# Two adaptive-norm layers: time-mix, quantized FFN, three-branch attention, recurrent FFN

A Trainium2 kernel in Tile, and a series of changes to it. Each change is traced through the code, then its result is given.

The kernel keeps eight sequences of 512 tokens resident in `xs` and adds four sublayers to it in turn: a time-mix scan, a block-quantized matmul, an attention with three branches, and a gated recurrent stage. PE does the matmuls and transposes into PSUM, VectorE and ScalarE evacuate and compute, and GpSimd takes SBUF-only elementwise work. In the attention phase each sequence `b` runs four head groups. Each group's 32 items go through `score` and `weigh`, with `score` written `AHEAD` items in front, and the results accumulate in `out_ps`. Pools give each tag a fixed number of slots, and the semaphores that order writers, readers and slot reuse are generated from the tile accesses.

## The inputs

The reference program's inputs, by name, type and shape:

~~~text
L0_attn_x: float32 [8, 512, 128]
L0_attn_w: float32 [128]
L0_attn_u: float32 [128]
L0_attn_time_mix_k: float32 [1, 1, 128]
L0_attn_time_mix_v: float32 [1, 1, 128]
L0_attn_time_mix_r: float32 [1, 1, 128]
L0_attn_Wk: float32 [128, 128]
L0_attn_Wv: float32 [128, 128]
L0_attn_Wr: float32 [128, 128]
L0_attn_Wo: float32 [128, 128]
L0_ffn_weight: float32 [128, 128]
L0_ffn_bias: float32 [128]
L0_c: float32 [8, 128]
L0_wmod: float32 [128, 768]
L1_attn_w_cq: float32 [128, 96]
L1_attn_g_qnorm: float32 [96]
L1_attn_w_dq_nope: float32 [96, 512]
L1_attn_w_dq_rope: float32 [96, 1024]
L1_attn_w_ckv: float32 [128, 32]
L1_attn_g_kvnorm: float32 [32]
L1_attn_w_dk_nope: float32 [32, 512]
L1_attn_w_dv: float32 [32, 512]
L1_attn_w_krope: float32 [128, 64]
L1_attn_w_imp: float32 [128, 1]
L1_attn_w_selk: float32 [128, 1536]
L1_attn_w_selv: float32 [128, 512]
L1_attn_w_wink: float32 [128, 1536]
L1_attn_w_winv: float32 [128, 512]
L1_attn_w_gate: float32 [128, 3]
L1_attn_w_proj: float32 [512, 128]
L1_ffn_wf: float32 [128, 128]
L1_ffn_uf: float32 [128, 128]
L1_ffn_bf: float32 [128]
L1_ffn_wi: float32 [128, 128]
L1_ffn_ui: float32 [128, 128]
L1_ffn_bi: float32 [128]
L1_ffn_wc: float32 [128, 128]
L1_ffn_uc: float32 [128, 128]
L1_ffn_bc: float32 [128]
L1_ffn_wo: float32 [128, 128]
L1_ffn_uo: float32 [128, 128]
L1_ffn_bo: float32 [128]
L1_ffn_in_c: float32 [128]
L1_c: float32 [8, 128]
L1_wmod: float32 [128, 768]
~~~

## The kernel

This version passes the check below.

~~~python
import math
from contextlib import ExitStack
import numpy as np
import concourse.bass as bass
import concourse.tile as tile
from concourse import mybir
from concourse.masks import make_identity
from concourse._compat import with_exitstack
FP = mybir.dt.float32
BF = mybir.dt.bfloat16
U32 = mybir.dt.uint32
AF = mybir.ActivationFunctionType
ALU = mybir.AluOpType
AX = mybir.AxisListType
PSUM = bass.MemoryType.PSUM
B, T, D = 8, 512, 128
NC = T // 128
H, NOPE, ROPE, VD = 16, 32, 64, 32
HD = NOPE + ROPE
HALF = ROPE // 2
HG = 4
NG = H // HG
QL, KVL = 96, 32
KEEP = 32
LN_EPS = 1e-5
RMS_EPS = 1e-6
NEG = -3.0e38
AHEAD = 3
A_COLS = [("cT0", 8), ("cT1", 8), ("tmk", 1), ("tmv", 1), ("tmr", 1), ("w", 1), ("u", 1), ("fbias", 1),
          ("wmod0", 768), ("wkT", 128), ("wvT", 128), ("wrT", 128), ("woT", 128), ("fw", 128), ("wmod1", 768)]
B_COLS = [("wc", 128), ("wd", 1536), ("g", 1), ("wkr", 64), ("wimp", 1), ("wgate", 3), ("wselk", 1536),
          ("wselv", 512), ("wwink", 1536), ("wwinv", 512), ("wproj", 512),
          ("cos", NC * HALF), ("sin", NC * HALF), ("ranks", KEEP)]
C_COLS = [("wfT", 128), ("ufT", 128), ("wiT", 128), ("uiT", 128), ("wcT", 128), ("ucT", 128), ("woT", 128),
          ("uoT", 128), ("bf", 1), ("bi", 1), ("bc", 1), ("bo", 1), ("inc", 1)]
def _width(cols):
    return sum(n for _, n in cols)
def _views(t, cols):
    out, at = {}, 0
    for name, n in cols:
        out[name] = t[:, at : at + n]
        at += n
    return out
@with_exitstack
def adaln_kernel(ctx: ExitStack, tc: tile.TileContext, x, pa, pb, pc, out, dbg=None):
    nc = tc.nc
    V, S, G, PE = nc.vector, nc.scalar, nc.gpsimd, nc.tensor
    const = ctx.enter_context(tc.tile_pool(name="const", bufs=1))
    small = ctx.enter_context(tc.tile_pool(name="small", bufs=2))
    xs = const.tile([128, B, NC, D], FP, name="xs")
    l0 = ctx.enter_context(ExitStack())
    l0c = l0.enter_context(tc.tile_pool(name="l0const", bufs=1))
    wa = l0c.tile([128, _width(A_COLS)], FP, name="wa")
    wb = const.tile([128, _width(B_COLS)], FP, name="wb")
    nc.scalar.dma_start(out=wa, in_=pa)
    for b in range(B):
        nc.sync.dma_start(out=xs[:, b, :, :], in_=x[b].rearrange("(c p) d -> p c d", p=128))
    nc.gpsimd.dma_start(out=wb, in_=pb)
    WA, WB = _views(wa, A_COLS), _views(wb, B_COLS)
    ident = const.tile([128, 128], FP, name="ident")
    make_identity(nc, ident)
    def rsqrt(dst, v, n, key):
        sd = small.tile([128, n], FP, name=f"sd_{key}", tag=f"sd{n}")
        S.activation(sd, v, AF.Sqrt)
        V.reciprocal(dst, sd)
        t = small.tile([128, n], FP, name=f"nt_{key}", tag=f"nt{n}")
        V.tensor_tensor(t, dst, dst, ALU.mult)
        V.tensor_tensor(t, t, v, ALU.mult)
        V.tensor_scalar(t, t, -0.5, 1.5, ALU.mult, ALU.add)
        V.tensor_tensor(dst, dst, t, ALU.mult)
    def ln_stats(pool, key):
        n = B * NC
        st = pool.tile([128, n, 6], FP, name=f"st_{key}", tag="st")
        mv = pool.tile([128, n, 2], FP, name=f"mv_{key}", tag="mv")
        xf = xs.rearrange("p b c d -> p (b c) d")
        for i in range(n):
            V.bn_stats(st[:, i, :], xf[:, i, :])
            V.bn_aggr(mv[:, i, :], st[:, i, :])
        ve = pool.tile([128, n], FP, name=f"ve_{key}", tag="ve")
        V.tensor_scalar(ve, mv[:, :, 1], LN_EPS, None, ALU.add)
        rs = pool.tile([128, n], FP, name=f"rs_{key}", tag="rs")
        rsqrt(rs, ve, n, key)
        return mv, rs
    def normed(dst, stats, b):
        mv, rs = stats
        for c in range(NC):
            i = b * NC + c
            V.tensor_scalar(dst[:, c, :], xs[:, b, c, :], mv[:, i, 0:1], rs[:, i : i + 1], ALU.subtract, ALU.mult)
    def transposed(ps, src):
        for c in range(NC):
            PE.transpose(ps[:, c * 128 : (c + 1) * 128], src[:, c, :], ident)
    def add_residual(oT, ps, b):
        for c in range(NC):
            PE.transpose(ps[:, c * 128 : (c + 1) * 128], oT[:, c * 128 : (c + 1) * 128], ident)
        xb = xs[:, b, :, :].rearrange("p c d -> p (c d)")
        V.tensor_tensor(xb, ps, xb, ALU.add)
    def dump(i):
        if dbg is not None:
            for b in range(B):
                nc.sync.dma_start(out=dbg[i, b].rearrange("(c p) d -> p c d", p=128), in_=xs[:, b, :, :])
    mods = []
    cbc = l0c.tile([128, B, 256], FP, name="cbc")
    with tc.tile_pool(name="modp", bufs=1) as mp, tc.tile_pool(name="modps", bufs=2, space=PSUM) as mps:
        sil = []
        for l in range(2):
            c_in = WA[f"cT{l}"]
            sg = mp.tile([128, B], FP, name=f"sg{l}")
            S.activation(sg, c_in, AF.Sigmoid)
            si = mp.tile([128, B], FP, name=f"si{l}")
            V.tensor_tensor(si, sg, c_in, ALU.mult)
            sil.append(si)
        for l in range(2):
            ps = mps.tile([128, 6, B], FP, name=f"modps{l}", tag="modps")
            for j in range(6):
                PE.matmul(ps[:, j, :], lhsT=WA[f"wmod{l}"][:, j * 128 : (j + 1) * 128], rhs=sil[l], start=True, stop=True)
            m = const.tile([128, 6, B], FP, name=f"mod{l}")
            V.tensor_copy(m, ps)
            for j in (1, 4):
                V.tensor_scalar(m[:, j, :], m[:, j, :], 1.0, None, ALU.add)
            for j in (2, 5):
                sgn = mp.tile([128, B], FP, name=f"sgn{l}{j}")
                V.tensor_scalar(sgn, m[:, j, :], 0.0, 2.0, ALU.is_ge, ALU.mult)
                mag = mp.tile([128, B], FP, name=f"mag{l}{j}")
                V.scalar_tensor_tensor(mag, m[:, j, :], -1.0, m[:, j, :], ALU.mult, ALU.max)
                V.tensor_scalar(mag, mag, 0.25, None, ALU.max)
                V.scalar_tensor_tensor(m[:, j, :], sgn, -1.0, mag, ALU.add, ALU.mult)
            mods.append(m)
        sbc = mp.tile([128, B, 128], FP, name="sbc")
        G.tensor_copy(sbc, sil[0].unsqueeze(2).to_broadcast([128, B, 128]))
        for b in range(B):
            ps = mps.tile([128, 256], FP, name=f"cbps{b}", tag="cbps")
            PE.matmul(ps, lhsT=sbc[:, b, :], rhs=WA["wmod0"][:, 384:640], start=True, stop=True)
            S.copy(cbc[:, b, :], ps)
        V.tensor_scalar(cbc[:, :, 128:256], cbc[:, :, 128:256], 1.0, None, ALU.add)
    mod0, mod1 = mods
    with tc.tile_pool(name="l0a1", bufs=1) as p1, tc.tile_pool(name="l0a", bufs=2) as pl, tc.tile_pool(
        name="l0aps", bufs=2, space=PSUM
    ) as pp:
        wmix = {}
        for n, m in (("wkT", "tmk"), ("wvT", "tmv"), ("wrT", "tmr")):
            om = p1.tile([128, 1], FP, name=f"om_{m}")
            V.tensor_scalar(om, WA[m], -1.0, 1.0, ALU.mult, ALU.add)
            w1 = p1.tile([128, 128], FP, name=f"{n}1")
            V.tensor_scalar(w1, WA[n], WA[m], None, ALU.mult)
            w2 = p1.tile([128, 128], FP, name=f"{n}2")
            V.tensor_scalar(w2, WA[n], om, None, ALU.mult)
            wmix[n] = (w1, w2)
        wn = p1.tile([128, 1], FP, name="wn")
        S.activation(wn, WA["w"], AF.Exp)
        V.tensor_scalar(wn, wn, -1.0, None, ALU.mult)
        nu = p1.tile([128, 1], FP, name="nu")
        V.tensor_scalar(nu, WA["u"], -1.0, None, ALU.mult)
        stats = ln_stats(p1, "l0a")
        for b in range(B):
            xn = pl.tile([128, NC, D], FP, name=f"xn0_{b}", tag="xn")
            normed(xn, stats, b)
            tp = pp.tile([128, T], FP, name=f"tp0_{b}", tag="tp")
            transposed(tp, xn)
            hT = pl.tile([128, T + 1], FP, name=f"h0_{b}", tag="hT")
            G.memset(hT[:, 0:1], 0.0)
            S.activation(hT[:, 1:], tp, AF.Identity, bias=mod0[:, 0, b : b + 1], scale=mod0[:, 1, b : b + 1])
            kvr = []
            for n in ("wkT", "wvT", "wrT"):
                ps = pp.tile([128, T], FP, name=f"{n}_{b}", tag=n)
                PE.matmul(ps, lhsT=wmix[n][0], rhs=hT[:, 1:], start=True, stop=False)
                PE.matmul(ps, lhsT=wmix[n][1], rhs=hT[:, 0:T], start=False, stop=True)
                kvr.append(ps)
            k, v, r = kvr
            mx = pl.tile([128, T + 1], FP, name=f"mx_{b}", tag="mx")
            aa = pl.tile([128, T + 1], FP, name=f"aa_{b}", tag="aa")
            bb = pl.tile([128, T + 1], FP, name=f"bb_{b}", tag="bb")
            G.memset(mx[:, 0:1], -1e38)
            G.memset(aa[:, 0:1], 0.0)
            G.memset(bb[:, 0:1], 0.0)
            V.tensor_tensor_scan(mx[:, 1:], wn.to_broadcast([128, T]), k, -1e38, ALU.add, ALU.max)
            d1 = pl.tile([128, T], FP, name=f"d1_{b}", tag="d1")
            G.tensor_tensor(d1, mx[:, 0:T], mx[:, 1:], ALU.subtract)
            d2 = pl.tile([128, T], FP, name=f"d2_{b}", tag="d2")
            V.tensor_tensor(d2, k, mx[:, 1:], ALU.subtract)
            q = pl.tile([128, T], FP, name=f"q_{b}", tag="q")
            V.tensor_tensor(q, k, mx[:, 0:T], ALU.subtract)
            S.activation(d1, d1, AF.Exp, bias=wn)
            S.activation(d2, d2, AF.Exp)
            e1 = pl.tile([128, T], FP, name=f"e1_{b}", tag="e1")
            S.activation(e1, q, AF.Relu, bias=WA["u"])
            S.activation(e1, e1, AF.Exp, scale=-1.0)
            e2 = pl.tile([128, T], FP, name=f"e2_{b}", tag="e2")
            S.activation(e2, q, AF.Relu, bias=nu, scale=-1.0)
            S.activation(e2, e2, AF.Exp, scale=-1.0)
            er = pl.tile([128, T], FP, name=f"er_{b}", tag="er")
            S.activation(er, r, AF.Exp, scale=-1.0)
            ev = pl.tile([128, T], FP, name=f"ev_{b}", tag="ev")
            V.tensor_tensor(ev, v, d2, ALU.mult)
            V.tensor_tensor_scan(aa[:, 1:], d1, ev, 0.0, ALU.mult, ALU.add)
            V.tensor_tensor_scan(bb[:, 1:], d1, d2, 0.0, ALU.mult, ALU.add)
            num = pl.tile([128, T], FP, name=f"num_{b}", tag="num")
            V.tensor_tensor(num, v, e2, ALU.mult)
            G.tensor_tensor(aa[:, 0:T], aa[:, 0:T], e1, ALU.mult)
            G.tensor_tensor(num, num, aa[:, 0:T], ALU.add)
            den = pl.tile([128, T], FP, name=f"den_{b}", tag="den")
            V.tensor_tensor(den, bb[:, 0:T], e1, ALU.mult)
            V.tensor_tensor(den, den, e2, ALU.add)
            V.scalar_tensor_tensor(den, er, 1.0, den, ALU.add, ALU.mult)
            V.reciprocal(den, den)
            V.tensor_tensor(num, num, den, ALU.mult)
            ops = pp.tile([128, T], FP, name=f"o0_{b}", tag="tp")
            PE.matmul(ops, lhsT=WA["woT"], rhs=num, start=True, stop=True)
            oT = pl.tile([128, T], FP, name=f"oT0_{b}", tag="oT")
            S.activation(oT, ops, AF.Identity, scale=mod0[:, 2, b : b + 1], bias=0.0)
            rp = pp.tile([128, T], FP, name=f"rp0_{b}", tag="tp")
            add_residual(oT, rp, b)
    dump(0)
    def mx_quantize(dst, src, nb, pool, key):
        am = pool.tile([128, nb], FP, name=f"am_{key}", tag="am")
        V.tensor_reduce(am, src, AX.X, ALU.max, apply_absolute_value=True)
        sc = pool.tile([128, nb], FP, name=f"sc_{key}", tag="sc")
        V.tensor_scalar(sc, am, 1.0 / 7.5, 1e-30, ALU.mult, ALU.max)
        rc = pool.tile([128, nb], FP, name=f"rc_{key}", tag="rc")
        V.reciprocal(rc, sc)
        z = pool.tile([128, nb, 32], FP, name=f"z_{key}", tag="z")
        V.tensor_tensor(z, src, rc.unsqueeze(2).to_broadcast([128, nb, 32]), ALU.mult)
        e = pool.tile([128, nb, 32], FP, name=f"e_{key}", tag="e")
        V.tensor_scalar(e.bitcast(U32), z.bitcast(U32), 0x7F800000, None, ALU.bitwise_and)
        m1 = pool.tile([128, nb, 32], FP, name=f"m1_{key}", tag="m1")
        V.tensor_scalar(m1, e, 1.0, 1.5 * 2.0**20, ALU.max, ALU.mult)
        m2 = pool.tile([128, nb, 32], FP, name=f"m2_{key}", tag="m2")
        V.tensor_scalar(m2, e, 1.0, 1.5 * 2.0**20 + 0.125, ALU.max, ALU.mult)
        q1 = pool.tile([128, nb, 32], FP, name=f"q1_{key}", tag="q1")
        V.tensor_tensor(q1, z, m1, ALU.add)
        V.tensor_tensor(q1, q1, m1, ALU.subtract)
        q2 = pool.tile([128, nb, 32], FP, name=f"q2_{key}", tag="q2")
        G.tensor_tensor(q2, z, m2, ALU.add)
        G.tensor_tensor(q2, q2, m2, ALU.subtract)
        V.tensor_tensor(q1, q1, q2, ALU.min)
        V.tensor_tensor(dst, q1, sc.unsqueeze(2).to_broadcast([128, nb, 32]), ALU.mult)
    with tc.tile_pool(name="l0f1", bufs=1) as p1, tc.tile_pool(name="l0f", bufs=2) as pl, tc.tile_pool(
        name="l0fps", bufs=2, space=PSUM
    ) as pp:
        wq = p1.tile([128, 4, 32], FP, name="wq")
        mx_quantize(wq, WA["fw"].rearrange("p (n k) -> p n k", k=32), 4, p1, "w")
        wps = pp.tile([128, 128], FP, name="wps", tag="tp")
        PE.transpose(wps, wq.rearrange("p n k -> p (n k)"), ident)
        wqT = p1.tile([128, 128], FP, name="wqT")
        S.copy(wqT, wps)
        gbias = p1.tile([128, B], FP, name="gbias")
        V.tensor_scalar(gbias, mod0[:, 5, :], WA["fbias"], None, ALU.mult)
        stats = ln_stats(p1, "l0f")
        for b in range(B):
            h = pl.tile([128, NC, D], FP, name=f"hf_{b}", tag="h")
            normed(h, stats, b)
            cb = cbc[:, b, :].unsqueeze(1)
            V.tensor_tensor(h, h, cb[:, :, 128:256].to_broadcast([128, NC, D]), ALU.mult)
            G.tensor_tensor(h, h, cb[:, :, 0:128].to_broadcast([128, NC, D]), ALU.add)
            xd = pl.tile([128, NC, D], FP, name=f"xd_{b}", tag="xd")
            mx_quantize(
                xd.rearrange("p c (n k) -> p (c n) k", k=32), h.rearrange("p c (n k) -> p (c n) k", k=32),
                NC * 4, pl, f"x{b}",
            )
            tp = pp.tile([128, T], FP, name=f"tpf_{b}", tag="tp")
            transposed(tp, xd)
            xdT = pl.tile([128, T], FP, name=f"xdT_{b}", tag="xdT")
            S.copy(xdT, tp)
            ops = pp.tile([128, T], FP, name=f"of_{b}", tag="o")
            PE.matmul(ops, lhsT=wqT, rhs=xdT, start=True, stop=True)
            oT = pl.tile([128, T], FP, name=f"oTf_{b}", tag="oT")
            S.activation(oT, ops, AF.Identity, scale=mod0[:, 5, b : b + 1], bias=gbias[:, b : b + 1])
            rp = pp.tile([128, T], FP, name=f"rpf_{b}", tag="rp")
            add_residual(oT, rp, b)
    l0.close()
    dump(1)
    sa, ca = mod1[:, 0, :], mod1[:, 1, :]
    with ExitStack() as st:
        keep = st.enter_context(tc.tile_pool(name="l1keep", bufs=1))
        hT = keep.tile([128, B, T], FP, name="hT1")
        nqT = keep.tile([128, B, T], FP, name="nqT")
        sel = keep.tile([128, B, 4, KEEP], FP, name="sel")
        gate = keep.tile([128, B, 3], FP, name="gate")
        wd = WB["wd"]
        V.tensor_scalar(wd, wd, WB["g"], None, ALU.mult)
        mask = keep.tile([128, T], FP, name="mask")
        G.memset(mask, 0.0)
        G.affine_select(
            mask, mask, pattern=[[-1, T]], compare_op=ALU.is_ge, fill=NEG, base=T - 128, channel_multiplier=1
        )
        with tc.tile_pool(name="l1p1", bufs=1) as p1, tc.tile_pool(name="l1p", bufs=2) as pl, tc.tile_pool(
            name="l1pps", bufs=2, space=PSUM
        ) as pp, tc.tile_pool(name="l1pps1", bufs=1, space=PSUM) as pp1:
            xn = p1.tile([128, B, NC, D], FP, name="xn1")
            cq = p1.tile([128, B, NC, 128], FP, name="cq")
            ss = p1.tile([128, B, NC, 2], FP, name="ss")
            hsum = p1.tile([128, B], FP, name="hsum")
            wimp = p1.tile([128, B, B], FP, name="wimp")
            G.memset(wimp, 0.0)
            for b in range(B):
                V.tensor_copy(wimp[:, b, b : b + 1], WB["wimp"])
            sps = pp1.tile([B, T], FP, name="sps")
            stats = ln_stats(p1, "l1a")
            for b in range(B):
                normed(xn[:, b, :, :], stats, b)
                tp = pp.tile([128, T], FP, name=f"tp1_{b}", tag="tp")
                transposed(tp, xn[:, b, :, :])
                S.activation(hT[:, b, :], tp, AF.Identity, bias=sa[:, b : b + 1], scale=ca[:, b : b + 1])
                V.tensor_reduce(hsum[:, b : b + 1], hT[:, b, :], AX.X, ALU.add)
                PE.matmul(sps, lhsT=wimp[:, b, :], rhs=hT[:, b, :], start=(b == 0), stop=(b == B - 1))
                cps = pp.tile([128, NC, 128], FP, name=f"cps_{b}", tag="cps")
                for c in range(NC):
                    PE.matmul(cps[:, c, :], lhsT=hT[:, b, c * 128 : (c + 1) * 128], rhs=WB["wc"], start=True, stop=True)
                S.copy(cq[:, b, :, :], cps)
                sq = pl.tile([128, NC, 128], FP, name=f"sq_{b}", tag="sq")
                G.tensor_tensor(sq, cq[:, b, :, :], cq[:, b, :, :], ALU.mult)
                V.tensor_reduce(ss[:, b, :, 0], sq[:, :, 0:QL], AX.X, ALU.add)
                V.tensor_reduce(ss[:, b, :, 1], sq[:, :, QL:128], AX.X, ALU.add)
            V.tensor_scalar(ss[:, :, :, 0], ss[:, :, :, 0], 1.0 / QL, RMS_EPS, ALU.mult, ALU.add)
            V.tensor_scalar(ss[:, :, :, 1], ss[:, :, :, 1], 1.0 / KVL, RMS_EPS, ALU.mult, ALU.add)
            rr = p1.tile([128, B * NC * 2], FP, name="rr")
            rsqrt(rr, ss.rearrange("p b c k -> p (b c k)"), B * NC * 2, "rms")
            rr4 = rr.rearrange("p (b c k) -> p b c k", b=B, k=2)
            for b in range(B):
                V.tensor_tensor(
                    cq[:, b, :, 0:QL], cq[:, b, :, 0:QL], rr4[:, b, :, 0:1].to_broadcast([128, NC, QL]), ALU.mult
                )
                G.tensor_tensor(
                    cq[:, b, :, QL:128], cq[:, b, :, QL:128], rr4[:, b, :, 1:2].to_broadcast([128, NC, KVL]), ALU.mult
                )
                tp = pp.tile([128, T], FP, name=f"tpq_{b}", tag="tp")
                transposed(tp, cq[:, b, :, :])
                S.copy(nqT[:, b, :], tp)
            hbc = p1.tile([128, B, 128], FP, name="hbc")
            G.tensor_copy(hbc, hsum.unsqueeze(2).to_broadcast([128, B, 128]))
            gps = pp1.tile([128, B, 3], FP, name="gps")
            for b in range(B):
                PE.matmul(gps[:, b, :], lhsT=hbc[:, b, :], rhs=WB["wgate"], start=True, stop=True)
            gm = p1.tile([128, B], FP, name="gm")
            V.tensor_reduce(gm, gps, AX.X, ALU.max)
            V.tensor_tensor(gate, gps, gm.unsqueeze(2).to_broadcast([128, B, 3]), ALU.subtract)
            S.activation(gate, gate, AF.Exp, scale=1.0 / T)
            V.tensor_reduce(gm, gate, AX.X, ALU.add)
            V.reciprocal(gm, gm)
            V.tensor_tensor(gate, gate, gm.unsqueeze(2).to_broadcast([128, B, 3]), ALU.mult)
            s0 = p1.tile([B, T], FP, name="s0")
            V.tensor_copy(s0, sps)
            s1 = p1.tile([B, T], FP, name="s1")
            src = s0
            for i in range(KEEP // 8):
                m8 = p1.tile([B, 8], FP, name=f"m8_{i}")
                V.max(m8, src)
                V.match_replace(s1, m8, src, -3.4e38)
                src = s1
            slot = p1.tile([B, T], FP, name="slot")
            V.tensor_tensor(slot, s0, s1, ALU.not_equal)
            ones = p1.tile([B, T], FP, name="ones")
            G.memset(ones, 1.0)
            V.tensor_tensor_scan(s1, ones, slot, 0.0, ALU.mult, ALU.add)
            V.tensor_tensor(slot, slot, s1, ALU.mult)
            slps = pp1.tile([128, NC, B], FP, name="slps")
            for c in range(NC):
                PE.transpose(slps[:, c, :], slot[:, c * 128 : (c + 1) * 128], ident[0:B, 0:B])
            slT = p1.tile([128, NC, B], FP, name="slT")
            V.tensor_copy(slT, slps)
            for b in range(B):
                oh = pl.tile([128, NC, KEEP], FP, name=f"oh_{b}", tag="oh")
                V.tensor_tensor(
                    oh, slT[:, :, b : b + 1].to_broadcast([128, NC, KEEP]),
                    WB["ranks"].unsqueeze(1).to_broadcast([128, NC, KEEP]), ALU.is_equal,
                )
                ps = pp1.tile([128, KEEP], FP, name=f"sel_{b}", tag="selps")
                for c in range(NC):
                    PE.matmul(ps, lhsT=xn[:, b, c, :], rhs=oh[:, c, :], start=(c == 0), stop=(c == NC - 1))
                S.activation(
                    sel[:, b, :, :], ps.unsqueeze(1).to_broadcast([128, 4, KEEP]), AF.Identity,
                    bias=sa[:, b : b + 1], scale=ca[:, b : b + 1],
                )
        cosT = WB["cos"].rearrange("p (c f) -> p c f", f=HALF)
        sinT = WB["sin"].rearrange("p (c f) -> p c f", f=HALF)
        qscale = 1.0 / math.sqrt(HD)
        wq_n = wd[0:QL, 0:512].rearrange("k (h d) -> k h d", d=NOPE)
        wq_r = wd[0:QL, 512:1536].rearrange("k (h d) -> k h d", d=ROPE)
        wk_n = wd[QL:128, 0:512]
        wv_1 = wd[QL:128, 512:1024]
        ww_k = WB["wwink"].rearrange("k (h d) -> k h d", d=HD)
        ws_k = WB["wselk"].rearrange("k (h d) -> k h d", d=HD)
        wproj = WB["wproj"].rearrange("k (g d) -> k g d", d=D)
        pb_ = st.enter_context(tc.tile_pool(name="l1b", bufs=2))
        pg = st.enter_context(tc.tile_pool(name="l1g", bufs=2))
        p1 = st.enter_context(tc.tile_pool(name="l1s", bufs=1))
        ptk = st.enter_context(tc.tile_pool(name="l1t", bufs=2))
        pi = st.enter_context(tc.tile_pool(name="l1i", bufs=5))
        ps_s = st.enter_context(tc.tile_pool(name="ps_s", bufs=2, space=PSUM))
        ps_t = st.enter_context(tc.tile_pool(name="ps_t", bufs=2, space=PSUM))
        ps_o = st.enter_context(tc.tile_pool(name="ps_o", bufs=2, space=PSUM))
        ps_p = st.enter_context(tc.tile_pool(name="ps_p", bufs=2, space=PSUM))
        def rope(dst1, dst2, x1, x2, co, si, shape, key):
            t = []
            for i, (a, b_) in enumerate(((x1, co), (x2, si), (x1, si), (x2, co))):
                r = p1.tile(shape, FP, name=f"rt{i}_{key}", tag=f"rt{i}")
                V.tensor_tensor(r, a, b_, ALU.mult)
                t.append(r)
            G.tensor_tensor(dst1, t[0], t[1], ALU.subtract)
            G.tensor_tensor(dst2, t[2], t[3], ALU.add)
        evac_n = [0]
        def evac(dst, src):
            evac_n[0] += 1
            if evac_n[0] % 3 == 0:
                S.copy(dst, src)
            else:
                V.tensor_copy(dst, src)
        def heads(name, b, g, tok):
            dst = p1.tile([HD, HG, T], FP, name=f"{name}T_{b}_{g}", tag=f"{name}T")
            for j in range(HG):
                ps = ps_p.tile([HD, NC, 128], FP, name=f"{name}p_{b}_{g}_{j}", tag="pj")
                for c in range(NC):
                    PE.transpose(ps[:, c, :], tok[:, c, j, :], ident)
                if name == "q":
                    S.activation(dst[:, j, :], ps.rearrange("p c t -> p (c t)"), AF.Copy, scale=qscale)
                else:
                    evac(dst[:, j, :], ps.rearrange("p c t -> p (c t)"))
            return dst
        def projected(name, b, g, src, wn_, wr_):
            tok = ptk.tile([128, NC, HG, HD], FP, name=f"{name}_{b}_{g}", tag="tok")
            hs = slice(g * HG, (g + 1) * HG)
            parts = []
            for i, w in enumerate((wn_[:, hs, :], wr_[:, hs, 0:HALF], wr_[:, hs, HALF:ROPE])):
                ps = ps_p.tile([128, NC, HG, 32], FP, name=f"{name}m{i}_{b}_{g}", tag="pj")
                for c in range(NC):
                    PE.matmul(ps[:, c, :, :], lhsT=src[:, c * 128 : (c + 1) * 128], rhs=w, start=True, stop=True)
                if i == 0:
                    S.copy(tok[:, :, :, 0:NOPE], ps)
                else:
                    parts.append(ps)
            co = cosT.unsqueeze(2).to_broadcast([128, NC, HG, HALF])
            si = sinT.unsqueeze(2).to_broadcast([128, NC, HG, HALF])
            rope(
                tok[:, :, :, NOPE : NOPE + HALF], tok[:, :, :, NOPE + HALF :], parts[0], parts[1], co, si,
                [128, NC, HG, HALF], f"{name}_{b}_{g}",
            )
            return tok
        for b in range(B):
            kps = ps_p.tile([128, NC, ROPE], FP, name=f"kr_{b}", tag="pj")
            for c in range(NC):
                PE.matmul(kps[:, c, :], lhsT=hT[:, b, c * 128 : (c + 1) * 128], rhs=WB["wkr"], start=True, stop=True)
            kraw = pb_.tile([128, NC, ROPE], FP, name=f"kraw_{b}", tag="kraw")
            S.activation(kraw, kps, AF.Copy, scale=1.0 / H)
            krope = pb_.tile([128, NC, ROPE], FP, name=f"krope_{b}", tag="krope")
            rope(krope[:, :, 0:HALF], krope[:, :, HALF:], kraw[:, :, 0:HALF], kraw[:, :, HALF:], cosT, sinT,
                 [128, NC, HALF], f"kr_{b}")
            stok = p1.tile([KEEP, H, HD], FP, name=f"stok_{b}", tag="stok")
            parts = []
            for i, w in enumerate((ws_k[:, :, 0:NOPE], ws_k[:, :, NOPE : NOPE + HALF], ws_k[:, :, NOPE + HALF :])):
                ps = ps_p.tile([KEEP, H, 32], FP, name=f"sk{i}_{b}", tag="pj")
                PE.matmul(ps, lhsT=sel[:, b, 0, :], rhs=w, start=True, stop=True)
                if i == 0:
                    S.copy(stok[:, :, 0:NOPE], ps)
                else:
                    parts.append(ps)
            rope(
                stok[:, :, NOPE : NOPE + HALF], stok[:, :, NOPE + HALF :], parts[0], parts[1],
                cosT[0:KEEP, 0:1, :].to_broadcast([KEEP, H, HALF]), sinT[0:KEEP, 0:1, :].to_broadcast([KEEP, H, HALF]),
                [KEEP, H, HALF], f"sk_{b}",
            )
            sT = pb_.tile([HD, H, KEEP], FP, name=f"sT_{b}", tag="sT")
            ps = ps_p.tile([HD, H, KEEP], FP, name=f"sTp_{b}", tag="pj")
            for h in range(H):
                PE.transpose(ps[:, h, :], stok[:, h, :], ident[0:KEEP, 0:KEEP])
            S.copy(sT, ps)
            bd = pb_.tile([128, NG, HG, VD], FP, name=f"bd_{b}", tag="bd")
            G.memset(bd, 0.0)
            ps = ps_p.tile([128, NG, HG, VD], FP, name=f"sv_{b}", tag="pj")
            PE.matmul(ps, lhsT=sel[:, b, :, :], rhs=WB["wselv"], start=True, stop=True)
            for j in range(HG):
                js = slice(32 * j, 32 * (j + 1))
                V.tensor_scalar(bd[js, :, j, :], ps[js, :, j, :], gate[js, b, 1:2], None, ALU.mult)
            accT = p1.tile([128, NG, T], FP, name=f"accT_{b}", tag="accT")
            for g in range(NG):
                qtok = projected("q", b, g, nqT[0:QL, b, :], wq_n, wq_r)
                qT = heads("q", b, g, qtok)
                k1 = ptk.tile([128, NC, HG, HD], FP, name=f"k1_{b}_{g}", tag="tok")
                ps = ps_p.tile([128, NC, HG, NOPE], FP, name=f"k1p_{b}_{g}", tag="pj")
                for c in range(NC):
                    PE.matmul(
                        ps[:, c, :, :], lhsT=nqT[QL:128, b, c * 128 : (c + 1) * 128],
                        rhs=wk_n[:, g * 128 : (g + 1) * 128], start=True, stop=True,
                    )
                S.copy(k1[:, :, :, 0:NOPE], ps)
                G.tensor_copy(k1[:, :, :, NOPE:], krope.unsqueeze(2).to_broadcast([128, NC, HG, ROPE]))
                k1T = heads("k1", b, g, k1)
                k3 = projected("k3", b, g, hT[:, b, :], ww_k[:, :, 0:NOPE], ww_k[:, :, NOPE:])
                k3T = heads("k3", b, g, k3)
                vs = []
                for i in range(2):
                    ps = ps_p.tile([128, NC, HG * VD], FP, name=f"v{i}p_{b}_{g}", tag="pj")
                    for c in range(NC):
                        cs = slice(c * 128, (c + 1) * 128)
                        PE.matmul(
                            ps[:, c, :], lhsT=hT[:, b, cs] if i else nqT[QL:128, b, cs],
                            rhs=(WB["wwinv"] if i else wv_1)[:, g * 128 : (g + 1) * 128], start=True, stop=True,
                        )
                    vt = pg.tile([128, NC, HG * VD], FP, name=f"v{i}_{b}_{g}", tag=f"v{i}")
                    S.activation(vt, ps, AF.Copy, scale=gate[:, b, 2 * i : 2 * i + 1])
                    vs.append(vt)
                out_ps = ps_o.tile([128, T], FP, name=f"o_{b}_{g}", tag="o")
                sp = ps_s.tile([128, NC, HG, KEEP], FP, name=f"s2_{b}_{g}", tag="s")
                for t in range(NC):
                    for j in range(HG):
                        PE.matmul(
                            sp[:, t, j, :], lhsT=qT[:, j, t * 128 : (t + 1) * 128], rhs=sT[:, g * HG + j, :],
                            start=True, stop=True,
                        )
                m2 = pg.tile([128, NC, HG], FP, name=f"m2_{b}_{g}", tag="m2")
                V.tensor_reduce(m2, sp, AX.X, ALU.max)
                p2 = p1.tile([128, NC, HG, KEEP], FP, name=f"p2_{b}_{g}", tag="p2")
                V.tensor_tensor(p2, sp, m2.unsqueeze(3).to_broadcast([128, NC, HG, KEEP]), ALU.subtract)
                S.activation(p2, p2, AF.Exp)
                r2 = pg.tile([128, NC, HG], FP, name=f"r2_{b}_{g}", tag="r2")
                V.tensor_reduce(r2, p2, AX.X, ALU.add)
                V.reciprocal(r2, r2)
                G.tensor_tensor(p2, p2, r2.unsqueeze(3).to_broadcast([128, NC, HG, KEEP]), ALU.mult)
                tp = ps_t.tile([128, NC, 128], FP, name=f"t2_{b}_{g}", tag="t")
                for t in range(NC):
                    PE.transpose(tp[:, t, :], p2[:, t, :, :].rearrange("p j k -> p (j k)"), ident)
                pT2 = p1.tile([128, T], FP, name=f"pT2_{b}_{g}", tag="pT2")
                evac(pT2, tp.rearrange("p t q -> p (t q)"))
                PE.matmul(
                    out_ps, lhsT=bd[:, g, :, :].rearrange("p j d -> p (j d)"), rhs=pT2, start=True, stop=False,
                    skip_group_check=True,
                )
                items = [(j, a, t) for j in range(HG) for a in range(2) for t in range(NC)]
                scores, probs, probsT = {}, {}, {}
                def score(i):
                    j, a, t = items[i]
                    n = (t + 1) * 128
                    kT = (k1T, k3T)[a]
                    sp = ps_s.tile([128, T], FP, name=f"s_{b}_{g}_{i}", tag="s")
                    PE.matmul(sp[:, 0:n], lhsT=qT[:, j, t * 128 : n], rhs=kT[:, j, 0:n], start=True, stop=True)
                    p = pi.tile([128, T], FP, name=f"p_{b}_{g}_{i}", tag="p")
                    nm = pi.tile([128, 1], FP, name=f"nm_{b}_{g}_{i}", tag="nm")
                    V.tensor_tensor_reduce(
                        out=p[:, 0:n], in0=sp[:, 0:n], in1=mask[:, T - n :], scale=-1.0, scalar=3.4e38,
                        op0=ALU.add, op1=ALU.min, accum_out=nm,
                    )
                    rs = pi.tile([128, 1], FP, name=f"rs_{b}_{g}_{i}", tag="rs")
                    S.activation(p[:, 0:n], p[:, 0:n], AF.Exp, bias=nm, scale=-1.0, accum_out=rs)
                    V.reciprocal(rs, rs)
                    G.tensor_scalar(p[:, 0:n], p[:, 0:n], rs, 1.0, ALU.mult, ALU.mult)
                    probs[i] = p
                def weigh(i):
                    j, a, t = items[i]
                    p = probs.pop(i)
                    tp = ps_t.tile([128, NC, 128], FP, name=f"t_{b}_{g}_{i}", tag="t")
                    for c in range(t + 1):
                        PE.transpose(tp[:, c, :], p[:, c * 128 : (c + 1) * 128], ident)
                    if t == 0:
                        probsT[0] = pg.tile([128, NC, T], FP, name=f"pT_{b}_{g}_{i}", tag="pT")
                    pT = probsT[0]
                    evac(pT[:, 0 : t + 1, t * 128 : (t + 1) * 128], tp[:, 0 : t + 1, :])
                    if t < NC - 1:
                        return
                    js = slice(j * VD, (j + 1) * VD)
                    for c in range(NC):
                        PE.matmul(
                            out_ps[js, c * 128 :], lhsT=vs[a][:, c, js], rhs=pT[:, c, c * 128 :],
                            start=False, stop=(a == 1 and c == NC - 1), skip_group_check=True,
                        )
                for i in range(-AHEAD, len(items)):
                    if i + AHEAD < len(items):
                        score(i + AHEAD)
                    if i >= 0:
                        weigh(i)
                evac(accT[:, g, :], out_ps)
            ops = ps_o.tile([128, T], FP, name=f"op_{b}", tag="o")
            for g in range(NG):
                PE.matmul(ops, lhsT=wproj[:, g, :], rhs=accT[:, g, :], start=(g == 0), stop=(g == NG - 1))
            oT = pb_.tile([128, T], FP, name=f"oT1_{b}", tag="oT")
            S.activation(oT, ops, AF.Copy, scale=mod1[:, 2, b : b + 1])
            rp = ps_t.tile([128, T], FP, name=f"rp1_{b}", tag="t")
            add_residual(oT, rp, b)
    dump(2)
    with tc.tile_pool(name="l1f1", bufs=1) as p1, tc.tile_pool(name="l1f", bufs=2) as pl, tc.tile_pool(
        name="l1fps", bufs=2, space=PSUM
    ) as pp:
        wc = p1.tile([128, _width(C_COLS)], FP, name="wc")
        nc.sync.dma_start(out=wc, in_=pc)
        WC = _views(wc, C_COLS)
        h2 = p1.tile([128, B, T], FP, name="h2")
        stats = ln_stats(p1, "l1f")
        for b in range(B):
            xn = pl.tile([128, NC, D], FP, name=f"xnf_{b}", tag="xn")
            normed(xn, stats, b)
            tp = pp.tile([128, T], FP, name=f"tp2_{b}", tag="tp")
            transposed(tp, xn)
            S.activation(
                h2[:, b, :], tp, AF.Identity, bias=mod1[:, 3, b : b + 1], scale=mod1[:, 4, b : b + 1]
            )
        cs = pl.tile([128, T], FP, name="c0", tag="c")
        V.tensor_copy(cs, WC["inc"].to_broadcast([128, T]))
        for s in range(B):
            gates = []
            for w, u, bias, fn in (("wfT", "ufT", "bf", AF.Sigmoid), ("wiT", "uiT", "bi", AF.Sigmoid), ("wcT", "ucT", "bc", AF.Tanh)):
                ps = pp.tile([128, T], FP, name=f"{w}_{s}", tag=w)
                PE.matmul(ps, lhsT=WC[w], rhs=h2[:, s, :], start=True, stop=False)
                PE.matmul(ps, lhsT=WC[u], rhs=cs, start=False, stop=True)
                r = pl.tile([128, T], FP, name=f"g{w}_{s}", tag=f"g{w}")
                S.activation(r, ps, fn, bias=WC[bias])
                gates.append(r)
            f, i, g = gates
            V.tensor_tensor(f, f, cs, ALU.mult)
            V.tensor_tensor(i, i, g, ALU.mult)
            cs = pl.tile([128, T], FP, name=f"c{s + 1}", tag="c")
            V.tensor_tensor(cs, f, i, ALU.add)
        for b in range(B):
            ps = pp.tile([128, T], FP, name=f"ho_{b}", tag="wfT")
            PE.matmul(ps, lhsT=WC["woT"], rhs=h2[:, b, :], start=True, stop=False)
            PE.matmul(ps, lhsT=WC["uoT"], rhs=cs, start=False, stop=True)
            oT = pl.tile([128, T], FP, name=f"oT2_{b}", tag="oT")
            S.activation(oT, ps, AF.Tanh, bias=WC["bo"])
            V.tensor_scalar(oT, oT, mod1[:, 5, b : b + 1], None, ALU.mult)
            rp = pp.tile([128, T], FP, name=f"rp2_{b}", tag="tp")
            add_residual(oT, rp, b)
            nc.sync.dma_start(out=out[b].rearrange("(c p) d -> p c d", p=128), in_=xs[:, b, :, :])
def _packs(i):
    f32 = np.float32
    def col(a):
        return np.asarray(a).reshape(128, 1)
    half = ROPE // 2
    freq = (f32(1.0) / (f32(10000.0) ** (np.arange(0, ROPE, 2, dtype=f32) / f32(ROPE)))).astype(f32)
    ang = np.outer(np.arange(T, dtype=f32), freq).astype(f32)
    def table(a):
        return a.astype(f32).reshape(NC, 128, half).transpose(1, 0, 2).reshape(128, NC * half)
    wd = np.zeros((128, 1536), f32)
    wd[:QL, :512] = i["L1_attn_w_dq_nope"]
    wd[:QL, 512:] = i["L1_attn_w_dq_rope"]
    wd[QL:, :512] = i["L1_attn_w_dk_nope"]
    wd[QL:, 512:1024] = i["L1_attn_w_dv"]
    a = {
        "cT0": i["L0_c"].T, "cT1": i["L1_c"].T, "tmk": col(i["L0_attn_time_mix_k"]),
        "tmv": col(i["L0_attn_time_mix_v"]), "tmr": col(i["L0_attn_time_mix_r"]), "w": col(i["L0_attn_w"]),
        "u": col(i["L0_attn_u"]), "fbias": col(i["L0_ffn_bias"]), "wmod0": i["L0_wmod"], "wmod1": i["L1_wmod"],
        "wkT": i["L0_attn_Wk"].T, "wvT": i["L0_attn_Wv"].T, "wrT": i["L0_attn_Wr"].T, "woT": i["L0_attn_Wo"].T,
        "fw": i["L0_ffn_weight"],
    }
    b = {
        "wc": np.concatenate([i["L1_attn_w_cq"], i["L1_attn_w_ckv"]], axis=1), "wd": wd,
        "g": np.concatenate([i["L1_attn_g_qnorm"], i["L1_attn_g_kvnorm"]]).reshape(128, 1),
        "wkr": i["L1_attn_w_krope"], "wimp": i["L1_attn_w_imp"], "wgate": i["L1_attn_w_gate"],
        "wselk": i["L1_attn_w_selk"], "wselv": i["L1_attn_w_selv"], "wwink": i["L1_attn_w_wink"],
        "wwinv": i["L1_attn_w_winv"],
        "wproj": i["L1_attn_w_proj"].reshape(NG, 128, D).transpose(1, 0, 2).reshape(128, NG * D),
        "cos": table(np.cos(ang)), "sin": table(np.sin(ang)),
        "ranks": np.broadcast_to(np.arange(1, KEEP + 1, dtype=f32), (128, KEEP)),
    }
    c = {n + "T": i[f"L1_ffn_{n}"].T for n in ("wf", "uf", "wi", "ui", "wc", "uc", "wo", "uo")}
    c.update({n: col(i[f"L1_ffn_{n}"]) for n in ("bf", "bi", "bc", "bo")})
    c["inc"] = col(i["L1_ffn_in_c"])
    return [
        np.ascontiguousarray(np.concatenate([np.asarray(p[n]) for n, _ in cols], axis=1))
        for p, cols in ((a, A_COLS), (b, B_COLS), (c, C_COLS))
    ]
def kernel(**inputs):
    import concourse.bacc as _bacc
    from concourse.bass_utils import run_bass_kernel_spmd as _run
    inputs = {n: np.asarray(v) for n, v in inputs.items()}
    pa, pb, pc = _packs(inputs)
    arrays = {"x_dram": np.ascontiguousarray(inputs["L0_attn_x"]), "pa_dram": pa, "pb_dram": pb, "pc_dram": pc}
    nc = _bacc.Bacc("TRN2", target_bir_lowering=False, num_devices=1)
    args = [nc.dram_tensor(n, a.shape, mybir.dt.from_np(a.dtype), kind="ExternalInput").ap() for n, a in arrays.items()]
    o = nc.dram_tensor("out_dram", (B, T, D), FP, kind="ExternalOutput").ap()
    dbg = None
    if DEBUG:
        dbg = nc.dram_tensor("dbg_dram", (3, B, T, D), FP, kind="ExternalOutput").ap()
    with tile.TileContext(nc) as tc:
        adaln_kernel(tc, *args, o, dbg)
    r = _run(nc, [arrays], core_ids=[0])
    return r.results[0]["out_dram"]
DEBUG = False
~~~

## The check

Each version is built for the chip and then run in the instruction-level simulator with its race detector on. The run must end, and the outputs must be finite and agree with the reference within bounds. A version can fail by a data race (a PSUM bank conflict among them), a semaphore race, a deadlock, NaN or inf, wrong values, a read of memory that it has not written, or a refusal by the build. The simulator fills memory that was never written with NaN and refuses most reads of bytes that still belong to an earlier tile. Tile gives a tile its slot at its first write; tiles of one tag take their slots in the order in which the code first writes them, while other ready work may be reordered; a deadlock over slots is found when the kernel is built.

## Change 1, to the kernel above

~~~diff
--- before.py
+++ after.py
@@ -7,7 +7,6 @@
 from concourse.masks import make_identity
 from concourse._compat import with_exitstack
 FP = mybir.dt.float32
-BF = mybir.dt.bfloat16
 U32 = mybir.dt.uint32
 AF = mybir.ActivationFunctionType
 ALU = mybir.AluOpType
@@ -25,7 +24,7 @@
 LN_EPS = 1e-5
 RMS_EPS = 1e-6
 NEG = -3.0e38
-AHEAD = 3
+AHEAD = 4
 A_COLS = [("cT0", 8), ("cT1", 8), ("tmk", 1), ("tmv", 1), ("tmr", 1), ("w", 1), ("u", 1), ("fbias", 1),
           ("wmod0", 768), ("wkT", 128), ("wvT", 128), ("wrT", 128), ("woT", 128), ("fw", 128), ("wmod1", 768)]
 B_COLS = [("wc", 128), ("wd", 1536), ("g", 1), ("wkr", 64), ("wimp", 1), ("wgate", 3), ("wselk", 1536),
@@ -42,7 +41,7 @@
         at += n
     return out
 @with_exitstack
-def adaln_kernel(ctx: ExitStack, tc: tile.TileContext, x, pa, pb, pc, out, dbg=None):
+def adaln_kernel(ctx: ExitStack, tc: tile.TileContext, x, pa, pb, pc, out):
     nc = tc.nc
     V, S, G, PE = nc.vector, nc.scalar, nc.gpsimd, nc.tensor
     const = ctx.enter_context(tc.tile_pool(name="const", bufs=1))
@@ -94,10 +93,6 @@
             PE.transpose(ps[:, c * 128 : (c + 1) * 128], oT[:, c * 128 : (c + 1) * 128], ident)
         xb = xs[:, b, :, :].rearrange("p c d -> p (c d)")
         V.tensor_tensor(xb, ps, xb, ALU.add)
-    def dump(i):
-        if dbg is not None:
-            for b in range(B):
-                nc.sync.dma_start(out=dbg[i, b].rearrange("(c p) d -> p c d", p=128), in_=xs[:, b, :, :])
     mods = []
     cbc = l0c.tile([128, B, 256], FP, name="cbc")
     with tc.tile_pool(name="modp", bufs=1) as mp, tc.tile_pool(name="modps", bufs=2, space=PSUM) as mps:
@@ -209,7 +204,6 @@
             S.activation(oT, ops, AF.Identity, scale=mod0[:, 2, b : b + 1], bias=0.0)
             rp = pp.tile([128, T], FP, name=f"rp0_{b}", tag="tp")
             add_residual(oT, rp, b)
-    dump(0)
     def mx_quantize(dst, src, nb, pool, key):
         am = pool.tile([128, nb], FP, name=f"am_{key}", tag="am")
         V.tensor_reduce(am, src, AX.X, ALU.max, apply_absolute_value=True)
@@ -267,7 +261,6 @@
             rp = pp.tile([128, T], FP, name=f"rpf_{b}", tag="rp")
             add_residual(oT, rp, b)
     l0.close()
-    dump(1)
     sa, ca = mod1[:, 0, :], mod1[:, 1, :]
     with ExitStack() as st:
         keep = st.enter_context(tc.tile_pool(name="l1keep", bufs=1))
@@ -384,9 +377,9 @@
         pg = st.enter_context(tc.tile_pool(name="l1g", bufs=2))
         p1 = st.enter_context(tc.tile_pool(name="l1s", bufs=1))
         ptk = st.enter_context(tc.tile_pool(name="l1t", bufs=2))
-        pi = st.enter_context(tc.tile_pool(name="l1i", bufs=5))
-        ps_s = st.enter_context(tc.tile_pool(name="ps_s", bufs=2, space=PSUM))
-        ps_t = st.enter_context(tc.tile_pool(name="ps_t", bufs=2, space=PSUM))
+        pi = st.enter_context(tc.tile_pool(name="l1i", bufs=6))
+        ps_s = st.enter_context(tc.tile_pool(name="ps_s", bufs=3, space=PSUM))
+        ps_t = st.enter_context(tc.tile_pool(name="ps_t", bufs=1, space=PSUM))
         ps_o = st.enter_context(tc.tile_pool(name="ps_o", bufs=2, space=PSUM))
         ps_p = st.enter_context(tc.tile_pool(name="ps_p", bufs=2, space=PSUM))
         def rope(dst1, dst2, x1, x2, co, si, shape, key):
@@ -573,7 +566,6 @@
             S.activation(oT, ops, AF.Copy, scale=mod1[:, 2, b : b + 1])
             rp = ps_t.tile([128, T], FP, name=f"rp1_{b}", tag="t")
             add_residual(oT, rp, b)
-    dump(2)
     with tc.tile_pool(name="l1f1", bufs=1) as p1, tc.tile_pool(name="l1f", bufs=2) as pl, tc.tile_pool(
         name="l1fps", bufs=2, space=PSUM
     ) as pp:
@@ -663,11 +655,7 @@
     nc = _bacc.Bacc("TRN2", target_bir_lowering=False, num_devices=1)
     args = [nc.dram_tensor(n, a.shape, mybir.dt.from_np(a.dtype), kind="ExternalInput").ap() for n, a in arrays.items()]
     o = nc.dram_tensor("out_dram", (B, T, D), FP, kind="ExternalOutput").ap()
-    dbg = None
-    if DEBUG:
-        dbg = nc.dram_tensor("dbg_dram", (3, B, T, D), FP, kind="ExternalOutput").ap()
     with tile.TileContext(nc) as tc:
-        adaln_kernel(tc, *args, o, dbg)
+        adaln_kernel(tc, *args, o)
     r = _run(nc, [arrays], core_ids=[0])
     return r.results[0]["out_dram"]
-DEBUG = False
~~~

The change raises `AHEAD` from 3 to 4, gives `pi` six buffers, `ps_s` three and `ps_t` one, and removes `BF` and the debug dump code. Two things are to be checked: whether every `ps_t` tile of tag `t`, including `rp1`, can get the single slot after its previous holder's last reader, and whether `pi` has slots for all `p`, `nm` and `rs` tiles live across `score` and `weigh`.

Tag `t` has three kinds of holder. The `t2` tile is written by four transposes and read by `evac(pT2, ...)`. Each of the 32 `weigh` tiles is written by `t + 1` transposes and read by one `evac(pT[:, 0 : t + 1, ...` line. `rp1` is read by `V.tensor_tensor(xb, ps, xb, ALU.add)`. Each of these reads is written before the next tile of the tag. The evacuations need `pT` or `pT2` slots, and those are freed by matmuls into `out_ps` from earlier lines. Every wait for the one slot points backward, `rp1` included, so no circle forms.

In `pi`, the loop writes `score(i + AHEAD)` before `weigh(i)`. When item i + 4 first writes `p`, items i to i + 3 still await their transposes, so five `p` tiles are live against six slots. `nm` is last read by the `AF.Exp` activation, and `rs` by `G.tensor_scalar`, both inside the `score` call that writes them. Six slots cover each tag. The PSUM pools take 3 + 1 + 2 + 2 buffers of one bank, eight as before. The removed names `BF`, `dbg`, `dump` and `DEBUG` have no remaining use.

Verdict: it passes the check.

Result: the version passed the check.

## Change 2, to the kernel above

~~~diff
--- before.py
+++ after.py
@@ -52,11 +52,13 @@
     l0c = l0.enter_context(tc.tile_pool(name="l0const", bufs=1))
     wa = l0c.tile([128, _width(A_COLS)], FP, name="wa")
     wb = const.tile([128, _width(B_COLS)], FP, name="wb")
+    wc = const.tile([128, _width(C_COLS)], FP, name="wc")
     nc.scalar.dma_start(out=wa, in_=pa)
     for b in range(B):
         nc.sync.dma_start(out=xs[:, b, :, :], in_=x[b].rearrange("(c p) d -> p c d", p=128))
     nc.gpsimd.dma_start(out=wb, in_=pb)
-    WA, WB = _views(wa, A_COLS), _views(wb, B_COLS)
+    nc.gpsimd.dma_start(out=wc, in_=pc)
+    WA, WB, WC = _views(wa, A_COLS), _views(wb, B_COLS), _views(wc, C_COLS)
     ident = const.tile([128, 128], FP, name="ident")
     make_identity(nc, ident)
     def rsqrt(dst, v, n, key):
@@ -405,7 +407,7 @@
             else:
                 V.tensor_copy(dst, src)
         def heads(name, b, g, tok):
-            dst = p1.tile([HD, HG, T], FP, name=f"{name}T_{b}_{g}", tag=f"{name}T")
+            dst = pg.tile([HD, HG, T], FP, name=f"{name}T_{b}_{g}", tag=f"{name}T")
             for j in range(HG):
                 ps = ps_p.tile([HD, NC, 128], FP, name=f"{name}p_{b}_{g}_{j}", tag="pj")
                 for c in range(NC):
~~~

The change loads `pc` into a new `wc` tile in `const` at the start, keeps the later `wc` load in `l1f1`, and moves the `heads` tiles from `p1` to the two-buffer pool `pg`. Two things are to be checked: whether the final phase's `WC` views refer to a loaded, live `wc`, and whether all pools open together in the attention phase fit in a partition of SBUF.

The final phase still runs `wc = p1.tile([128, _width(C_COLS)], FP, name="wc")`, loads it with `nc.sync.dma_start(out=wc, in_=pc)` and rebinds `WC`. Its views name a tile that is loaded and live there. The copy in `const` is read by nothing but occupies 1029 floats, about 4 KiB per partition, throughout.

In the attention phase, `const` holds `xs` 16, `wb` 25.9, `wc` 4 and under 1 KiB of small tiles: 46.8 KiB. `small` adds 1.5, `keep` 38.1 and `l1b` 16. A `heads` tile is 4 × 512 floats, 8 KiB. Its three tags in the two-buffer `pg` take 48 KiB, so `l1g` is 24.25 + 48 = 72.25 KiB, while `l1s` keeps 26.

These six pools total about 200.6 KiB. The Trainium skill's "SBUF — State Buffer" gives about 208 KiB usable, leaving just over 7. The next pool, `l1t`, needs two `tok` buffers of 4 × 4 × 96 floats, 12 KiB, so it cannot be placed and the build stops there.

Verdict: the build refuses it.

Result: the version was refused by the build.

~~~text
ValueError: Not enough space for pool "l1t" with 12 kb per partition, max_allocated=0 in MemoryType.SB. There was 7.1875 kb per partition left
  Pool allocated at kernel.py:388
  line 672, in kernel: adaln_kernel(tc, *args, o, dbg)
~~~

## Change 3, to the kernel above

~~~diff
--- before.py
+++ after.py
@@ -384,9 +384,9 @@
         pg = st.enter_context(tc.tile_pool(name="l1g", bufs=2))
         p1 = st.enter_context(tc.tile_pool(name="l1s", bufs=1))
         ptk = st.enter_context(tc.tile_pool(name="l1t", bufs=2))
-        pi = st.enter_context(tc.tile_pool(name="l1i", bufs=5))
-        ps_s = st.enter_context(tc.tile_pool(name="ps_s", bufs=2, space=PSUM))
-        ps_t = st.enter_context(tc.tile_pool(name="ps_t", bufs=2, space=PSUM))
+        pi = st.enter_context(tc.tile_pool(name="l1i", bufs=6))
+        ps_s = st.enter_context(tc.tile_pool(name="ps_s", bufs=3, space=PSUM))
+        ps_t = st.enter_context(tc.tile_pool(name="ps_t", bufs=1, space=PSUM))
         ps_o = st.enter_context(tc.tile_pool(name="ps_o", bufs=2, space=PSUM))
         ps_p = st.enter_context(tc.tile_pool(name="ps_p", bufs=2, space=PSUM))
         def rope(dst1, dst2, x1, x2, co, si, shape, key):
~~~

The change sets `pi` to six buffers, `ps_s` to three and `ps_t` to one, with `AHEAD` left at 3. Two things are to be checked: whether `ps_s`, `ps_t`, `ps_o` and `ps_p` together fit in the eight PSUM banks, and whether each tile of tag `t` can take the single `ps_t` slot without waiting on work that itself waits for that tile.

The Trainium skill's "PSUM — Partial Sum Buffer" gives eight banks of 2 KiB per partition. The `s`, `t` and `o` tiles each hold 512 floats per partition, exactly one bank. The largest `pj` tiles, such as `[HD, NC, 128]` and `[128, NC, HG, 32]`, hold 512 floats too. The buffers sum to 3 + 1 + 2 + 2 = 8 banks. The pools `l1pps` and `l1pps1` belong to a `with` block that ends before `ps_s` opens, so all eight banks are free.

In a group, `t2` is transposed and copied out to `pT2`. Then each `weigh(i)` transposes into its `tp` and copies it out to `pT` before `weigh(i + 1)` is written. The copy needs a `pT` slot. There are two, and the older tile's readers are four `out_ps` matmuls of an earlier `weigh`. `out_ps` already has its slot from the `rhs=pT2` matmul. `rp1` follows the last group and is read by the residual add. No reader needs a later tile of the tag, so the slot passes along in code order.

Verdict: it passes the check.

Result: the version passed the check.

## Change 4, on top of change 1

~~~diff
--- before.py
+++ after.py
@@ -377,9 +377,9 @@
         pg = st.enter_context(tc.tile_pool(name="l1g", bufs=2))
         p1 = st.enter_context(tc.tile_pool(name="l1s", bufs=1))
         ptk = st.enter_context(tc.tile_pool(name="l1t", bufs=2))
-        pi = st.enter_context(tc.tile_pool(name="l1i", bufs=6))
-        ps_s = st.enter_context(tc.tile_pool(name="ps_s", bufs=3, space=PSUM))
-        ps_t = st.enter_context(tc.tile_pool(name="ps_t", bufs=1, space=PSUM))
+        pi = st.enter_context(tc.tile_pool(name="l1i", bufs=4))
+        ps_s = st.enter_context(tc.tile_pool(name="ps_s", bufs=2, space=PSUM))
+        ps_t = st.enter_context(tc.tile_pool(name="ps_t", bufs=2, space=PSUM))
         ps_o = st.enter_context(tc.tile_pool(name="ps_o", bufs=2, space=PSUM))
         ps_p = st.enter_context(tc.tile_pool(name="ps_p", bufs=2, space=PSUM))
         def rope(dst1, dst2, x1, x2, co, si, shape, key):
~~~

The change sets `pi` to four buffers, `ps_s` to two and `ps_t` to two, while `AHEAD` stays at 4. Two things are to be checked: whether the `p` tile of `score(i + AHEAD)` can get a `pi` slot when the code writes that call before `weigh(i)`, and whether two `ps_s` slots let each `sp` tile be written without a circular wait.

With `AHEAD` at 4, `score(0)` to `score(3)` fill the four `p` slots, and `score(4)` is written before `weigh(0)`. The first write of item 4's `p` is `V.tensor_tensor_reduce`, which needs the slot of item 0. That slot is freed by the one transpose in `weigh(0)`, where `t` is 0. It reads item 0's finished `p` and `ident`, and takes a `ps_t` slot whose earlier holder is read out by `evac` or, for `rp1`, by the add in `add_residual`. Nothing in it needs item 4. It is ready work that the scheduler may place ahead of the reduction still without a slot. The same holds for each i: `p` of item i + 4 waits on `weigh(i)`, which reads only older `p` tiles.

In `ps_s`, item 4's `sp` takes the slot of item 2, last read by item 2's reduction, whose `p` already has a slot. Item 6 reuses item 4's slot, which is freed once item 4's reduction runs after `weigh(0)`. No `weigh` line touches `ps_s`, so each chain ends in older work. `nm` and `rs` are last read inside their own `score`, so no circle forms.

Verdict: it passes the check.

Result: the version passed the check.
